# A change to a kernel

A Trainium2 kernel in raw Bass. Each change is traced through the code before it is run; then its result is given, and at the end why.

## The inputs

From the reference program:

~~~python
kernel_name = 'mk_gnn_ffn_d1_gnn_r8_1ae234'
~~~

The reference program's inputs, by name, type and shape:

~~~text
x: float32 [6250, 512]
src: int32 [100000]
dst: int32 [100000]
edge_attr_8: float32 [100000, 8]
L0_gnn_Wq: float32 [512, 512]
L0_gnn_bq: float32 [512]
L0_gnn_Wk: float32 [512, 512]
L0_gnn_bk: float32 [512]
L0_gnn_Wv: float32 [512, 512]
L0_gnn_bv: float32 [512]
L0_gnn_Wo: float32 [512, 512]
L0_gnn_bo: float32 [512]
L0_ffn_Wa: float32 [3, 160, 160]
L0_ffn_ba: float32 [3, 160]
L0_ffn_Ws: float32 [3, 160, 160]
L0_ffn_bs: float32 [3, 160]
~~~

## The kernel

This version passes the check below. Parts that the changes do not touch are left out, as marked.

~~~python
import concourse.bass as bass
from concourse import mybir
from contextlib import ExitStack
class Queue:
    def __init__(self, eng):
        self.eng, self.reached = eng, {}
    def wait_ge(self, sem, value):
        if value > self.reached.get(sem.name, 0):
            self.eng.wait_ge(sem, value)
            self.reached[sem.name] = value
def build(nc, x, src, dst, attr, wq, bq, wk, bk, wv, bv, wo, bo, waT, ba, wsT, bs, out):
    f32, i32 = mybir.dt.float32, mybir.dt.int32
    bf16, u16 = mybir.dt.bfloat16, mybir.dt.uint16
    ALU, ACT, AX = mybir.AluOpType, mybir.ActivationFunctionType, mybir.AxisListType
    N, E, D = 6250, 100000, 512
    W = 49
    TS = 782
    T = 832
    NB = T // 16
    NH = T // 8
    REC = 10
    YW = 520
    BIG = 1.0e30
    rows_of = [min(128, N - 128 * w) for w in range(W)]
    FULL = 127 * TS
    TAIL = E - FULL
    NCH = (TS + 7) // 8
    chn = [min(8, TS - 8 * c) for c in range(NCH)]
    NR = 8
    AHEAD = 4
    UNITS = 4 * W
    tn = [min(128, T - 128 * c) for c in range(7)]
    ctx = ExitStack()
    with ctx:
        def sb(name, shape, dt):
            return ctx.enter_context(nc.sbuf_tensor(name, shape, dt))
        def dram(name, shape, dt):
            return nc.dram_tensor(name, shape, dt, kind="Internal").ap()
        def sem(name):
            return ctx.enter_context(nc.semaphore(name))
        def sems(name, n):
            return [sem(f"{name}{i}") for i in range(n)]
        Qd = dram("q_scratch", (W * 128, D), f32)
        Kd = dram("k_scratch", (N, D), f32)
        Vd = dram("v_scratch", (N, YW), f32)
        recd = dram("rec_scratch", (128 * T, REC), f32)
        loTd = dram("lo_rows", (TS * 128,), bf16)
        srcTd = dram("src_rows", (TS * 128,), u16)
        loSd = dram("lo_sorted", (T * 128,), bf16)
        sfd = dram("seg_flags", (T * 128,), bf16)
        widd = dram("tile_window", (896,), i32)
        endd = dram("tile_ends", (2 * 896,), f32)
        R1 = sb("R1", [128, W * YW], f32)
        R2 = sb("R2", [128, T * REC], f32)
        R3 = sb("R3", [128, TS * REC], f32)
        rowR = sb("rowR", [128, 2, 2048], bf16)
        ident = sb("ident", [128, 128], f32)
        iotaF = sb("iotaF", [128, 128], f32)
        pidx = sb("pidx", [128, 1], f32)
        loS = sb("loS", [128, T], f32)
        dstS = sb("dstS", [128, T], i32)
        tAB = sb("tAB", [128, 2, T], f32)
        widr = sb("widr", [8, T], i32)
        small = sb("small", [128, 3376], f32)
# ... lines 65 to 68 left out
        PS = ctx.enter_context(nc.psum_tensor("banks", [128, 8 * 512], f32))
        BK = [PS[:, 512 * i:512 * i + 512] for i in range(8)]
        def carve(base, start=0):
            at = [start]
            def take(n, dt=f32):
                words = n if dt in (f32, i32) else (n + 1) // 2
                v = base[:, at[0]:at[0] + words]
                at[0] += words
                assert at[0] <= base.shape[1], (base.name, at[0])
                return v if dt == f32 else v.bitcast(dt)
            return take
        def bcast_last(ap, n, m):
            return ap.rearrange("p (t a) -> p t a", a=1).broadcast_to([128, n, m])
        a = carve(R1)
        iotaI = a(128).bitcast(i32)
# ... lines 84 to 89 left out
        Bs = a(1536, bf16)
        ar = carve(R2)
        Bt = [ar(3 * 48, bf16).rearrange("p (r n) -> p r n", r=3) for _ in range(2)]
        Bf = [ar(48) for _ in range(2)]
# ... lines 94 to 98 left out
        hiF = a(TS)
        inv = a(TS)
# ... lines 101 to 104 left out
        rec = R3[:, :].rearrange("p (t r) -> p t r", r=REC)
# ... lines 106 to 124 left out
        AT = [a2(8 * 128).rearrange("p (t n) -> p t n", n=128) for _ in range(3)]
        Cs = [a2(W * 9).rearrange("p (n t) -> p n t", t=9) for _ in range(3)]
        keep9 = a2(W * 9).rearrange("p (n t) -> p n t", t=9)
        GB = a2(8 * W).rearrange("p (t n) -> p t n", n=W)
# ... lines 129 to 131 left out
        ridx = small[:, 64:96].bitcast(i32).rearrange("p (a t) -> p a t", a=4)
# ... lines 133 to 142 left out
        OUTS = (Qd, Kd, Vd)
# ... lines 144 to 152 left out
        HB = (0, 7)
        GK = (1, 2, 6)
        s_iota = sem("s_iota")
        s_cv = sem("s_cv")
        s_v = sem("s_v")
        s_z = sem("s_z")
        s_src, s_dst, s_def, s_attr, s_wqkv = sem("s_src"), sem("s_dst"), sem("s_def"), sem("s_attr"), sem("s_wqkv")
        s_edge = sem("s_edge")
# ... lines 161 to 175 left out
        s_sc = sems("s_sc", 4)
# ... lines 177 to 191 left out
        def pv_unit(u):
            return divmod(u, 4)
        Qall = R1[:, 0:W * 512].rearrange("p (w n) -> p w n", n=512)
        L = R3[:, 0:T * 8].rearrange("p (b t h) -> p b t h", h=8, t=16)
# ... lines 196 to 208 left out
        s_rec, s_q, s_qz = sem("s_rec"), sem("s_q"), sem("s_qz")
# ... lines 210 to 214 left out
        KR = 16
# ... lines 216 to 219 left out
        ZB = c5(2 * 180).rearrange("p (k n) -> p k n", k=2)
        sfr = [c5(130, bf16) for _ in range(2)]
        Car = c5(2 * NB).rearrange("p (k b) -> p k b", k=2)
        QB = [PS[:, 1024 * i:1024 * i + 1024] for i in range(3)]
        s_r = sems("s_r", 2)
        s_sf = sems("s_sf", 2)
        s_k = sems("s_k", KR // 2)
# ... lines 227 to 234 left out
        VR = 16
        s_v2 = s_k + sems("s_v2", VR - KR // 2)
        v_base = [16 * T // (KR // 2) if i < KR // 2 else 0 for i in range(VR)]
        Vr = [b7(YW) for _ in range(VR)]
        ohTb = [small[:, 2048 + 512 * i:2560 + 512 * i].bitcast(bf16).rearrange("p (t n) -> p t n", n=128) for i in range(2)]
        EZ = c5(248)
        Yall = R1[:, :].rearrange("p (w n) -> p w n", n=YW)
        YB = [PS[:, 0:1024], PS[:, 1024:2048], PS[:, 2048:3072]]
        YP = 16
# ... lines 244 to 249 left out
        s_pvv, s_pva, s_yt, s_ya = sem("s_pvv"), sem("s_pva"), sem("s_yt"), sem("s_ya")
        def flat(ap):
            return ap.rearrange("p t h -> p (t h)")
        d = carve(R2)
        e_ = carve(R3)
        WoS = d(2048).rearrange("p (c n) -> p c n", c=4)
        XR = 8
        SR = 6
# ... lines 258 to 263 left out
        FT = e_(512, bf16)
# ... lines 265 to 267 left out
        G = (W + 1) // 2
# ... lines 269 to 274 left out
        def pair(g):
            return [w for w in (2 * g, 2 * g + 1) if w < W]
        def parts_of(w):
            return sc[w % SR][:, 144:180].bitcast(bf16)
        def wins(e, tag):
            return [e.alloc_register(f"{tag}{j}") for j in range(16)]
        block = ctx.enter_context(nc.Block())
        @block.sync
        def _(e):
            q = Queue(e)
            q.wait_ge(s_z, 1)
            for p0, p1 in ((0, 112), (112, 127)):
                e.dma_start(srcI[p0:p1, :], src[p0 * TS:p1 * TS].rearrange("(p t) -> p t", t=TS)).then_inc(s_src, 16)
            e.dma_start(srcI[127:128, 0:TAIL], src[FULL:E].rearrange("(p t) -> p t", p=1)).then_inc(s_src, 16)
            q.wait_ge(s_z, 2)
            for p0, p1 in ((0, 112), (112, 127)):
                e.dma_start(dstI[p0:p1, :], dst[p0 * TS:p1 * TS].rearrange("(p t) -> p t", t=TS)).then_inc(s_dst, 16)
            e.dma_start(dstI[127:128, 0:TAIL], dst[FULL:E].rearrange("(p t) -> p t", p=1)).then_inc(s_dst, 16)
            q.wait_ge(s_iota, 3)
            for p0, p1 in ((0, 112), (112, 127)):
                e.dma_start(at8[p0:p1, :], attr[p0 * TS:p1 * TS, :].rearrange("(p t) h -> p (t h)", t=TS)).then_inc(s_attr, 16)
            e.dma_start(at8[127:128, 0:TAIL * 8], attr[FULL:E, :].rearrange("(p t) h -> p (t h)", p=1)).then_inc(s_attr, 16)
            for n, w_ in enumerate((wq, wk, wv)):
                e.dma_start(W3[n], w_.rearrange("(c p) n -> p c n", p=128)).then_inc(s_wqkv, 16)
# ... lines 299 to 302 left out
            def load_x(w):
                n = rows_of[w]
                q.wait_ge(s_pt, w - 2)
                e.dma_start(xin[w % 3][0:n, :], x[128 * w:128 * w + n, :]).then_inc(s_x[w % 3], 16)
# ... lines 307 to 310 left out
                if part == 0:
                    if w + 3 < W:
                        load_x(w + 3)
                    return
                m = part - 1
                i = 3 * w + m
                n = rows_of[w]
                q.wait_ge(s_stv, i + 1)
                if m == 2:
                    q.wait_ge(s_cv, 10)
                e.dma_start(OUTS[m][128 * w:128 * w + n, :], stg[m][0:n, :]).then_inc(s_st[i % 3], 16)
            q.wait_ge(s_bias, 1)
            for w in range(3):
                load_x(w)
            for i, b_ in enumerate((bq, bk, bv)):
                e.dma_start(Bf[0][0:32, 16 * i:16 * i + 16], b_.rearrange("(p n) -> p n", n=16)).then_inc(s_bl, 16)
            e.dma_start(Bf[1][0:32, 0:16], bo.rearrange("(p n) -> p n", n=16)).then_inc(s_bl, 16)
            q.wait_ge(s_iota, 5)
            e.dma_start(recd.rearrange("(p a n) r -> p a (n r)", p=128, n=32),
                        defT.rearrange("p (a n) -> p a n", a=1).broadcast_to([128, T // 32, 32 * REC])).then_inc(s_def, 16)
            q.wait_ge(s_fwz, 6)
            def wload(to, of):
                e.dma_start(to, of, allow_slow_non_contiguous=True).then_inc(s_fw, 16)
            for pi_, (wT, bb) in enumerate(((waT, ba), (wsT, bs))):
                for k_, r_ in enumerate((0, 1, 35, 36)):
                    wload(W0[k_:k_ + 1, 128 * pi_:128 * pi_ + 128], wT[0, r_:r_ + 1, 0:128])
                    wload(W0[k_:k_ + 1, 256 + 32 * pi_:288 + 32 * pi_], wT[0, r_:r_ + 1, 128:160])
                W1 = (W1a, W1s)[pi_]
                wload(W1[:, 0:128], wT[1, 0:128, 0:128])
                wload(W1[:, 128 + 32 * pi_:160 + 32 * pi_], wT[1, 0:128, 128:160])
                wload(W1b[32 * pi_:32 * pi_ + 32, 128 * pi_:128 * pi_ + 128], wT[1, 128:160, 0:128])
                wload(W1b[32 * pi_:32 * pi_ + 32, 256 + 32 * pi_:288 + 32 * pi_], wT[1, 128:160, 128:160])
                wload(W2t[:, 4 * pi_ + 2 * pi_:4 * pi_ + 2 * pi_ + 2], wT[2, 0:128, 100:102])
                wload(W2t[32 * pi_:32 * pi_ + 32, 8 + 2 * pi_:10 + 2 * pi_], wT[2, 128:160, 100:102])
                for l in range(2):
                    wload(b01[:, 3 * l + pi_:3 * l + pi_ + 1], bb[l, 0:128].rearrange("(p a) -> p a", a=1))
                    wload(b01[32 * pi_:32 * pi_ + 32, 3 * l + 2:3 * l + 3], bb[l, 128:160].rearrange("(p a) -> p a", a=1))
# ... lines 348 to 363 left out
            def s_rows_of(c):
                n = chn[c]
                q.wait_ge(s_rows, 64)
                q.wait_ge(s_def, 16)
                q.wait_ge(s_at, 2 * (c - 3))
                e.dma_start(rowsL[c % 4][:, 0:128 * n], loTd[1024 * c:1024 * c + 128 * n]
                            .rearrange("(a n) -> a n", a=1).broadcast_to([128, 128 * n])).then_inc(s_rl[c % 4], 16)
                if c >= 3:
                    q.wait_ge(s_rank, rank_at[c - 3])
                e.dma_start(rowsS[c % 3][:, 0:128 * n], srcTd[1024 * c:1024 * c + 128 * n]
                            .rearrange("(a n) -> a n", a=1).broadcast_to([128, 128 * n])).then_inc(s_rs[c % 3], 16)
            s_rows_of(0)
            s_rows_of(1)
            s_rows_of(2)
            for c in range(NCH):
                if c + 3 < NCH:
                    s_rows_of(c + 3)
                for k in range(2):
                    if (c, k) in unit_s:
                        unit(unit_s[c, k])
            for c in range(NCH - 4, NCH):
                q.wait_ge(s_sc[c % 4], sc_at[c])
            q.wait_ge(s_pj, 3 * W)
            q.wait_ge(s_stv, 3 * W)
            q.wait_ge(s_ridx, NCH)
            q.wait_ge(s_rank, TS)
            e.dma_start(R2[:, :], recd.rearrange("(p t) r -> p (t r)", p=128)).then_inc(s_rec, 16)
            q.wait_ge(s_sfb, 7)
            for st, dd in ((loTb, loSd), (sfb, sfd)):
                e.dma_start(dd[0:768 * 128].rearrange("(c p n) -> p c n", p=128, n=128), st[:, 0:6, :]).then_inc(s_ss, 16)
                e.dma_start(dd[768 * 128:T * 128].rearrange("(p n) -> p n", n=128), st[0:64, 6, :]).then_inc(s_ss, 16)
            def rows2(b_):
                e.dma_start(rowR[:, b_ % 2, :], loSd[2048 * b_:2048 * b_ + 2048]
                            .rearrange("(a n) -> a n", a=1).broadcast_to([128, 2048])).then_inc(s_r[b_ % 2], 16)
            def flags(b_):
                e.dma_start(sfr[b_ % 2][:, 0:128], sfd[2048 * b_:2048 * b_ + 2048].rearrange("(t a n) -> t a n", a=1, n=128)
                            .broadcast_to([16, 8, 128])).then_inc(s_sf[b_ % 2], 16)
            q.wait_ge(s_ss, 64)
            q.wait_ge(s_at, 2 * NCH)
            rows2(0)
            rows2(1)
            q.wait_ge(s_sfb, 11)
            flags(0)
            flags(1)
            endk = endd.rearrange("(k c p) -> p k c", k=2, p=128)
# ... lines 409 to 435 left out
            def f_load(w):
                n = rows_of[w]
                q.wait_ge(s_out[w // 2 % 4], 32 * (w // XR))
                e.dma_start(xr[w % XR][0:n, :], x[128 * w:128 * w + n, :]).then_inc(s_xt[w // 2 % 4], 16)
            def f_store(w):
                n = rows_of[w]
                q.wait_ge(s_res, w + 1)
                q.wait_ge(s_xs, w + 1)
                e.dma_start(out[128 * w:128 * w + n, :], xr[w % XR][0:n, :]).then_inc(s_out[w // 2 % 4], 16)
            for w in range(XR):
                f_load(w)
            for g in range(G):
                if g:
                    for w in pair(g - 1):
                        f_store(w)
                    for w in pair(g + 3):
                        f_load(w)
            for w in pair(G - 1):
                f_store(w)
            for g in range(G - 4, G):
                q.wait_ge(s_out[g % 4], 32 * (g // 4) + 16 * len(pair(g)))
        @block.gpsimd
        def _(e):
            q = Queue(e)
            last_rec, last_node = e.alloc_register("last_rec"), e.alloc_register("last_node")
            e.reg_mov(last_rec, 128 * T - 1)
            e.reg_mov(last_node, N - 1)
            e.iota(iotaI, pattern=[[1, 128]], base=0, channel_multiplier=0).then_inc(s_iota, 1)
            e.iota(pI, pattern=[[0, 1]], base=0, channel_multiplier=1).then_inc(s_iota, 1)
            e.memset(R2[:, TAIL * 8:TS * 8], 0.0).then_inc(s_iota, 1)
            e.memset(defT, 0.0).then_inc(s_iota, 1)
            q.wait_ge(s_iota, 4)
            e.memset(defT.rearrange("p (t r) -> p t r", r=REC)[:, :, 8:9], -1.0).then_inc(s_iota, 1)
            for c in range(1, NCH, 10):
                n = chn[c]
                q.wait_ge(s_edge, 1)
                q.wait_ge(s_cv, 1)
                q.wait_ge(s_hist, c - NR + 1)
                for j in range(n):
                    ins = e.tensor_scalar(Bbf[c % NR][:, j // 2, :, j % 2], iotaF[:, 0:W], hiF[:, 8 * c + j:8 * c + j + 1], None, ALU.is_equal)
                ins.then_inc(s_hp, 1)
            e.iota(wI, pattern=[[128, 7]], base=0, channel_multiplier=1).then_inc(s_iota, 1)
            for c in range(NCH):
                q.wait_ge(s_bias, 1)
                q.wait_ge(s_def, 16)
                q.wait_ge(s_ridx, c + 1)
                for j in range(chn[c]):
                    e.indirect_dma_start(recd, bass.IndirectOffsetOnAxis(ap=ridx[:, c % 4, j:j + 1], axis=0), rec[:, 8 * c + j, :], None,
                                         bounds_check=last_rec, oob_is_err=False).then_inc(s_sc[c % 4], 16)
            q.wait_ge(s_loS, 2)
            q.wait_ge(s_L, 1)
            q.wait_ge(s_wb, 8)
            for i in range(3):
                q.wait_ge(s_st[i], 16 * W)
            q.wait_ge(s_pj, 3 * W)
            q.wait_ge(s_stv, 3 * W)
            for t in range(T):
                q.wait_ge(s_rd, t // 2 - KR // 2 + 1)
                e.indirect_dma_start(Kr[t // 2 % (KR // 2)][:, 512 * (t % 2):512 * (t % 2) + 512], None, Kd,
                                     bass.IndirectOffsetOnAxis(ap=dstS[:, t:t + 1], axis=0),
                                     bounds_check=last_node, oob_is_err=False).then_inc(s_k[t // 2 % (KR // 2)], 16)
            q.wait_ge(s_q1, T)
            e.memset(R1[:, 0:YP * YW], 0.0).then_inc(s_y0p, 1)
            for t in range(T):
                if t < VR:
                    q.wait_ge(s_rd, T // 2)
                q.wait_ge(s_yt, t - VR + 1)
                e.indirect_dma_start(Vr[t % VR], None, Vd, bass.IndirectOffsetOnAxis(ap=dstS[:, t:t + 1], axis=0),
                                     bounds_check=last_node, oob_is_err=False).then_inc(s_v2[t % VR], 16)
            def f_xs(w):
                n = rows_of[w]
                q.wait_ge(s_xn, w + 1)
                e.tensor_tensor(xr[w % XR][0:n, :], xr[w % XR][0:n, :], xn[w % 4][0:n, :], ALU.add).then_inc(s_xs, 1)
            for w in range(W):
                f_xs(w)
        @block.scalar
        def _(e):
            q = Queue(e)
            def unit(u):
                if u >= UNITS:
                    return
                w, part = pv_unit(u)
                if part == 0:
                    if w + 1 < W:
                        ln_root(w + 1)
                    n = rows_of[w]
                    q.wait_ge(s_pt, w + 1)
# ... lines 523 to 535 left out
            def ln_root(w):
                n, k = rows_of[w], w % 2
                q.wait_ge(s_ln, 3 * w + 3)
                e.activation(rs[0:n, k, 1:2], rs[0:n, k, 0:1], ACT.Sqrt).then_inc(s_lnq, 1)
            nabs = 0
            for c in range(NCH + AHEAD):
                if c == 9:
                    q.wait_ge(s_attr, 48)
                    e.copy(rec[:, :, 0:8], at8.rearrange("p (t h) -> p t h", h=8)).then_inc(s_bias, 1)
                if c == 32:
                    ln_root(0)
                if c < NCH and c % 6 == 2:
                    n = chn[c]
                    q.wait_ge(s_edge, 4)
                    q.wait_ge(s_cv, 9)
                    q.wait_ge(s_hist, c - NR + 1)
                    for j in range(n):
                        e.activation(Abf[c % NR][:, j // 2, :, j % 2], iotaF[:, :], ACT.Abs, bias=nlo0[:, 8 * c + j:8 * c + j + 1]).then_inc(s_habs, 1)
                    nabs += n
                    q.wait_ge(s_habs, nabs)
# ... lines 556 to 558 left out
            def s_at_of(c):
                n = chn[c]
                q.wait_ge(s_rl[c % 4], 16 * (c // 4 + 1))
                q.wait_ge(s_sg, c - 2)
                e.activation(AT[c % 3][:, 0:n, :], rowsL[c % 4][:, 0:128 * n].rearrange("p (t n) -> p t n", n=128),
                             ACT.Abs, bias=npidx[:, 0:1]).then_inc(s_at, 1)
                q.wait_ge(s_at, 2 * c + 1)
                e.activation(AT[c % 3][:, 0:n, :], AT[c % 3][:, 0:n, :], ACT.Relu, bias=one1[:, 0:1], scale=-1.0).then_inc(s_at, 1)
# ... lines 567 to 580 left out
            def load_q(w0, w1):
                e.dma_start(Qall[:, w0:w1, :], Qd[w0 * 128:w1 * 128, :].rearrange("(w p) n -> p w n", p=128)).then_inc(s_q, 16)
            for w0 in range(0, 32, 8):
                load_q(w0, w0 + 8)
            q.wait_ge(s_rec, 16)
            for c in range(NCH - 4, NCH):
                q.wait_ge(s_sc[c % 4], sc_at[c])
            e.copy(L, recS[:, :, :, 0:8]).then_inc(s_L, 1)
            load_q(32, 40)
# ... lines 590 to 606 left out
            def clear_some(i):
                zz = iotaF[:, 0:120].rearrange("p (a n) -> p a n", a=1).broadcast_to([128, 13, 120])
                w0 = YP + 3 * i
                q.wait_ge(s_q1, T)
                e.activation(R1[:, w0 * YW:(w0 + 3) * YW].rearrange("p (a n) -> p a n", n=120), zz, ACT.Copy, scale=0.0).then_inc(s_y0a, 1)
# ... lines 612 to 621 left out
            def p2_ex(b_):
                lh = flat(L[:, b_, :, :])
                q.wait_ge(s_dt, b_ + 1)
                e.activation(lh, BK[6][:, 128:256], ACT.Exp).then_inc(s_ex, 1)
            def p2_ohe(h_, i):
                bank = BK[7].bitcast(bf16).rearrange("p (t n) -> p t n", n=128)
                q.wait_ge(s_tv, h_ + 1)
                q.wait_ge(s_yt, 8 * h_ - 12 + 4 * i)
                q.wait_ge(s_car, 2)
                e.copy(oh[h_ % 2][:, 4 * i:4 * i + 4, :], bank[:, 4 * i:4 * i + 4, :]).then_inc(s_tve, 1)
            def heads(v, h0, h1_):
                return v[:, 65 * h0:65 * h1_].rearrange("p (h d) -> p h d", d=65)
            def p2_pva(t):
                ph = L[:, t // 16, t % 16, :]
                q.wait_ge(s_v2[t % VR], v_base[t % VR] + 16 * (t // VR + 1))
                q.wait_ge(s_ex, t // 16 + 1)
                for h in range(HA2, 8):
                    ins = e.activation(heads(Vr[t % VR], h, h + 1), heads(Vr[t % VR], h, h + 1), ACT.Copy, scale=ph[:, h:h + 1])
                ins.then_inc(s_pva, 1)
# ... lines 641 to 652 left out
            def f_yTe(w):
                n = rows_of[w]
                q.wait_ge(s_ft, w + 1)
                q.wait_ge(s_fo, w - 3)
                e.copy(yT[w % 4][:, :, 0:n], BK[0][:, :].rearrange("p (c n) -> p c n", c=4)[:, :, 0:n]).then_inc(s_yT, 1)
            def f_FT(g):
                FB = BK[3].bitcast(bf16)
                for i, w in enumerate(pair(g)):
                    n = rows_of[w]
                    v = FB[0:36, 256 * i:256 * i + 256].rearrange("p (q n) -> p q n", q=2)[:, :, 0:n]
                    o = FT[0:36, 256 * i:256 * i + 256].rearrange("p (q n) -> p q n", q=2)[:, :, 0:n]
                    q.wait_ge(s_fq, g + 1)
                    q.wait_ge(s_h1, 3 * g)
                    q.wait_ge(s_ftz, 1)
                    ins = e.copy(o, v)
                ins.then_inc(s_FT, 1)
            def f_h1r(g):
                C = 256 * len(pair(g))
                for k_, m_ in enumerate((128, 128, 64)):
                    q.wait_ge(s_h1, 3 * g + k_ + 1)
                    q.wait_ge(s_h2, 3 * g)
                    e.activation(h1[k_][0:m_, 0:C], BK[4 + k_][0:m_, 0:C], ACT.Relu, bias=b01[0:m_, k_:k_ + 1]).then_inc(s_h1r, 1)
            def f_h2r(g, k_):
                C = 256 * len(pair(g))
                m_ = 64 if k_ == 2 else 128
                q.wait_ge(s_h2, 3 * g + k_ + 1)
                q.wait_ge(s_h3, g)
                e.activation(h2[k_][0:m_, 0:C], BK[4 + k_][0:m_, 0:C], ACT.Relu, bias=b01[0:m_, 3 + k_:4 + k_]).then_inc(s_h2r, 1)
            def f_root(w):
                n, k = rows_of[w], w % 2
                q.wait_ge(s_l2e, w + 1)
                e.activation(rs[0:n, k, 1:2], rs[0:n, k, 0:1], ACT.Sqrt).then_inc(s_l2q, 1)
# ... lines 685 to 710 left out
        def _(e):
            q = Queue(e)
            nv = 0
            e.memset(srcI[:, TAIL:TS], 8191).then_inc(s_z, 1)
            e.memset(dstI[:, TAIL:TS], 0).then_inc(s_z, 1)
            q.wait_ge(s_iota, 1)
            e.tensor_copy(iotaF[:, :], iotaI).then_inc(s_cv, 1)
            q.wait_ge(s_iota, 2)
            e.tensor_copy(pidx[:, :], pI).then_inc(s_cv, 1)
            q.wait_ge(s_cv, 2)
            e.tensor_scalar(ident[:, :], iotaF[:, :], pidx[:, 0:1], None, ALU.is_equal).then_inc(s_cv, 1)
            e.tensor_scalar(low, iotaF[:, :], pidx[:, 0:1], None, ALU.is_lt).then_inc(s_cv, 1)
            e.tensor_scalar(upp, iotaF[:, :], pidx[:, 0:1], None, ALU.is_gt).then_inc(s_cv, 1)
            e.memset(onesf, 1.0).then_inc(s_cv, 1)
            e.memset(ones[:, :], 1.0).then_inc(s_cv, 1)
            e.tensor_scalar(npidx[:, :], pidx[:, 0:1], -1.0, None, ALU.mult).then_inc(s_cv, 1)
            e.memset(one1[:, :], 1.0).then_inc(s_cv, 1)
            for t_ in (W1a, W1s, W1b, W2t, b01, b2r):
                e.memset(t_, 0.0).then_inc(s_fwz, 1)
            q.wait_ge(s_src, 48)
            e.tensor_copy(srcF, srcI).then_inc(s_v, 1)
            e.tensor_scalar(tI, srcI, 7, None, ALU.logical_shift_right).then_inc(s_v, 1)
            nv += 2
            q.wait_ge(s_v, nv)
            e.tensor_copy(hiF, tI).then_inc(s_edge, 1)
            q.wait_ge(s_edge, 1)
            e.scalar_tensor_tensor(rec[:, :, 8:9].rearrange("p t a -> p (t a)"), hiF, -128.0, srcF, ALU.mult, ALU.add).then_inc(s_edge, 1)
            e.tensor_scalar(inv, hiF, 48.5, 1048576.0, ALU.is_gt, ALU.mult).then_inc(s_edge, 1)
            q.wait_ge(s_edge, 2)
            e.tensor_scalar(nlo0, rec[:, :, 8:9].rearrange("p t a -> p (t a)"), -1.0, None, ALU.mult).then_inc(s_edge, 1)
            e.tensor_copy(lo16, rec[:, :, 8:9].rearrange("p t a -> p (t a)")).then_inc(s_edge, 1)
            e.tensor_copy(hi16, hiF).then_inc(s_edge, 1)
            e.tensor_copy(ioX, iotaF[:, :].rearrange("p (g n r) -> p g n r", g=1, r=1).broadcast_to([128, 1, 128, 2])).then_inc(s_edge, 1)
            q.wait_ge(s_dst, 48)
            e.tensor_copy(rec[:, :, 9:10].bitcast(i32), dstI.rearrange("p (t a) -> p t a", a=1)).then_inc(s_edge, 1)
            for c in range(7):
                n = min(128, TS - 128 * c)
                q.wait_ge(s_tr, 2 * c + 2)
                e.tensor_copy(stl[0:n, c, :], BK[c % 2][0:n, 0:128]).then_inc(s_trv, 1)
                e.tensor_copy(stu[0:n, c, :], BK[c % 2][0:n, 128:256]).then_inc(s_trv, 1)
            def ln_stats(w):
                n, xt, k = rows_of[w], xin[w % 3], w % 2
                q.wait_ge(s_x[w % 3], 16 * (w // 3 + 1))
                e.bn_stats(st6[0:n, k, :], xt[0:n, :]).then_inc(s_ln, 1)
                q.wait_ge(s_ln, 3 * w + 1)
                e.bn_aggr(mv[0:n, k, :], st6[0:n, k, :]).then_inc(s_ln, 1)
                q.wait_ge(s_ln, 3 * w + 2)
                e.tensor_scalar(rs[0:n, k, 0:1], mv[0:n, k, 1:2], 1e-5, None, ALU.add).then_inc(s_ln, 1)
            def ln_out(w):
                nonlocal nv
                n, xt, k = rows_of[w], xin[w % 3], w % 2
                q.wait_ge(s_lnq, w + 1)
                e.reciprocal(rs[0:n, k, 0:1], rs[0:n, k, 1:2]).then_inc(s_v, 1)
                nv += 1
                q.wait_ge(s_v, nv)
                e.tensor_scalar(xt[0:n, :], xt[0:n, :], mv[0:n, k, 0:1], rs[0:n, k, 0:1], ALU.subtract, ALU.mult).then_inc(s_lnd, 1)
            def unit(u):
                if u >= UNITS:
                    return
                w, part = pv_unit(u)
                if part == 0 and w + 1 < W:
                    ln_stats(w + 1)
                if part == 1 and w + 1 < W:
                    ln_out(w + 1)
            def split_bias(k, n, bf, br, bt):
                e.tensor_copy(bt[0:32, 0, 0:n], bf[0:32, 0:n]).then_inc(s_bv, 1)
                q.wait_ge(s_bv, 4 * k + 1)
                e.tensor_tensor(br[0:32, 0:n], bf[0:32, 0:n], bt[0:32, 0, 0:n], ALU.subtract).then_inc(s_bv, 1)
                q.wait_ge(s_bv, 4 * k + 2)
                e.tensor_copy(bt[0:32, 1, 0:n], br[0:32, 0:n]).then_inc(s_bv, 1)
                q.wait_ge(s_bv, 4 * k + 3)
                e.tensor_tensor(bt[0:32, 2, 0:n], br[0:32, 0:n], bt[0:32, 1, 0:n], ALU.subtract).then_inc(s_bv, 1)
            def build_A(c, sm_):
                g = chn[c] // 2
                lo_c = lo16[:, 8 * c:8 * c + 2 * g].rearrange("p (g a r) -> p g a r", a=1, r=2).broadcast_to([128, g, 128, 2])
                e.tensor_tensor(Abf[c % NR][:, 0:g, :, :], lo_c, ioX.broadcast_to([128, g, 128, 2]), ALU.is_equal).then_inc(sm_, 1)
            def build_B(c, sm_):
                g = chn[c] // 2
                hi_c = hi16[:, 8 * c:8 * c + 2 * g].rearrange("p (g a r) -> p g a r", a=1, r=2).broadcast_to([128, g, W, 2])
                e.tensor_tensor(Bbf[c % NR][:, 0:g, :, :], hi_c, ioX[:, :, 0:W, :].broadcast_to([128, g, W, 2]), ALU.is_equal).then_inc(sm_, 1)
            for c in range(NCH + AHEAD):
# ... lines 792 to 799 left out
                if c < NCH:
                    q.wait_ge(s_hist, c - NR + 1)
                    q.wait_ge(s_edge, 7)
                    if c % 6 != 2:
                        build_A(c, s_hv)
# ... lines 805 to 812 left out
            q.wait_ge(s_htot, 2)
            e.tensor_scalar(sC, BK[1][:, 64:64 + W], 127.0, None, ALU.add).then_inc(s_v, 1)
            nv += 1
            q.wait_ge(s_v, nv)
            e.tensor_copy(sTi, sC).then_inc(s_v, 1)
            nv += 1
            q.wait_ge(s_v, nv)
            e.tensor_scalar(sTi, sTi, 7, None, ALU.logical_shift_right).then_inc(s_v, 1)
            nv += 1
            q.wait_ge(s_v, nv)
            e.tensor_scalar(sTf, sTi, 1.0, None, ALU.max).then_inc(s_v, 1)
            nv += 1
            q.wait_ge(s_v, nv)
# ... lines 826 to 848 left out
            q.wait_ge(s_v, nv)
            e.tensor_scalar(wI, wF, 48.0, None, ALU.min).then_inc(s_wid, 1)
            def s_ab_of(c):
                q.wait_ge(s_sh, c - NR + 1)
                q.wait_ge(s_psel, c - NR + 1)
                build_A(c, s_ab)
                build_B(c, s_ab)
# ... lines 856 to 873 left out
            def s_rank_of(c, j):
                t = 8 * c + j
                q.wait_ge(s_rs[c % 3], 16 * (c // 3 + 1))
                q.wait_ge(s_place, 7 * (c - 2) + 2)
                q.wait_ge(s_rank, t - 1)
                e.scalar_tensor_tensor(scr[j % 2], rowsS[c % 3][:, 128 * j:128 * j + 128], srcF[:, t:t + 1], low,
                                       ALU.is_equal, ALU.mult, accum_out=rank[:, c % 2, j:j + 1]).then_inc(s_rank, 1)
            def place(c, i):
# ... lines 882 to 889 left out
                elif i == 1:
                    q.wait_ge(s_place, 7 * c + 1)
                    e.tensor_reduce(psel[:, k, 0:n], GB[:, 0:n, :], AX.X, ALU.add).then_inc(s_psel, 1)
                elif i == 2:
                    q.wait_ge(s_psel, c + 1)
# ... lines 895 to 900 left out
                elif i == 4:
                    q.wait_ge(s_place, 7 * c + 3)
                    e.tensor_scalar(pi, pi, 7, None, ALU.logical_shift_right).then_inc(s_place, 1)
                elif i == 5:
                    q.wait_ge(s_place, 7 * c + 4)
# ... lines 906 to 909 left out
                elif i == 7:
                    q.wait_ge(s_place, 7 * c + 6)
                    e.tensor_tensor(av, af, inv[:, 8 * c:8 * c + n], ALU.add).then_inc(s_place, 1)
                else:
                    q.wait_ge(s_place, 7 * c + 7)
                    if c >= 4:
                        q.wait_ge(s_sc[c % 4], sc_at[c - 4])
                    e.scalar_tensor_tensor(ridx[:, c % 4, 0:n], bf_, float(T), av, ALU.mult, ALU.add).then_inc(s_ridx, 1)
            s_ab_of(0)
            s_ab_of(1)
# ... lines 920 to 957 left out
            e.tensor_copy(W0b[0:36, :], BK[7][0:36, 0:320]).then_inc(s_wb, 1)
            q.wait_ge(s_rec, 16)
            e.tensor_copy(loS[:, :], recT[:, :, 8]).then_inc(s_loS, 1)
            e.tensor_copy(dstS[:, :], recT[:, :, 9].bitcast(i32)).then_inc(s_loS, 1)
            for c in range(NCH - 4, NCH):
                q.wait_ge(s_sc[c % 4], sc_at[c])
            for c, n in enumerate(tn):
                q.wait_ge(s_lot, c + 1)
# ... lines 966 to 976 left out
            def p1_pr(i):
                q.wait_ge(s_q1, 2 * i + 2)
                q.wait_ge(s_k[i % (KR // 2)], 32 * (i // (KR // 2) + 1))
                e.tensor_tensor(Kr[i % (KR // 2)], QB[i % 3], Kr[i % (KR // 2)], ALU.mult).then_inc(s_pr, 1)
            def p1_rd(i):
                b_, k = i // 8, i // 8 % 2
                q.wait_ge(s_pr, i + 1)
                q.wait_ge(s_lb, b_ - 1)
                q.wait_ge(s_ss, 64)
                e.tensor_reduce(flat(Lr[k][:, 2 * (i % 8):2 * (i % 8) + 2, :]), Kr[i % (KR // 2)].rearrange("p (h d) -> p h d", d=64), AX.X, ALU.add).then_inc(s_rd, 1)
            def p1_lb(b_):
                q.wait_ge(s_rd, 8 * b_ + 8)
                q.wait_ge(s_L, 1)
                e.tensor_tensor(flat(L[:, b_, :, :]), flat(L[:, b_, :, :]), flat(Lr[b_ % 2]), ALU.add).then_inc(s_lb, 1)
            def p1_fwd(b_):
                q.wait_ge(s_lt, b_ + 1)
                q.wait_ge(s_sf[b_ % 2], 16 * (b_ // 2 + 1))
                q.wait_ge(s_ms, b_)
                q.wait_ge(s_ss, 64)
                e.tensor_tensor_scan(ZB[:, 0, b_:b_ + 128][:, ::-1], sfr[b_ % 2][:, 0:128], BK[7][:, 0:128],
                                     -BIG, ALU.add, ALU.max).then_inc(s_fs, 1)
            def p1_back(b_):
                q.wait_ge(s_fs, b_ + 1)
                q.wait_ge(s_idb, 3)
                e.tensor_tensor_scan(ZB[:, 1, b_:b_ + 128][:, ::-1], sfr[b_ % 2][:, 1:129][:, ::-1], ZB[:, 0, b_:b_ + 128],
                                     -BIG, ALU.add, ALU.max).then_inc(s_ms, 1)
# ... lines 1003 to 1051 left out
            def p2_ohT(h_):
                b_, i = h_ // 2, h_ % 2
                q.wait_ge(s_r[b_ % 2], 16 * (NB // 2 + b_ // 2 + 1))
                q.wait_ge(s_q1, T)
                q.wait_ge(s_tv, h_ - 1)
                q.wait_ge(s_car, 2)
                e.tensor_scalar(ohTb[i], rowR[:, b_ % 2, 1024 * i:1024 * i + 1024].rearrange("p (t n) -> p t n", n=128),
                                pidx[:, 0:1], None, ALU.is_equal).then_inc(s_oT, 1)
            q.wait_ge(s_q1, T)
            q.wait_ge(s_flag, 11)
# ... lines 1062 to 1081 left out
            def p2_fwd(b_):
                q.wait_ge(s_x2, b_ + 1)
                q.wait_ge(s_sf[b_ % 2], 16 * (NB // 2 + b_ // 2 + 1))
                q.wait_ge(s_z0, 8)
                q.wait_ge(s_m2, b_ - 1)
                e.tensor_tensor_scan(F2[b_ % 2], sfr[b_ % 2][:, 0:128], BK[6][:, 0:128],
                                     Car[:, 0, b_:b_ + 1], ALU.add, ALU.max).then_inc(s_f2, 1)
            def p2_back(b_):
                q.wait_ge(s_f2, b_ + 1)
                q.wait_ge(s_dt, b_ - 1)
                e.tensor_tensor_scan(D2[b_ % 2][:, ::-1], sfr[b_ % 2][:, 1:129][:, ::-1], F2[b_ % 2][:, ::-1],
                                     Car[:, 1, b_:b_ + 1], ALU.add, ALU.max).then_inc(s_m2, 1)
            def p2_less(b_):
                q.wait_ge(s_m2, b_ + 1)
                e.tensor_tensor(D2[b_ % 2], BK[6][:, 0:128], D2[b_ % 2], ALU.subtract).then_inc(s_d2, 1)
            def heads(v, h0, h1_):
                return v[:, 65 * h0:65 * h1_].rearrange("p (h d) -> p h d", d=65)
            def p2_pv(t):
                ph = L[:, t // 16, t % 16, :]
                q.wait_ge(s_v2[t % VR], v_base[t % VR] + 16 * (t // VR + 1))
                q.wait_ge(s_ex, t // 16 + 1)
                e.tensor_tensor(heads(Vr[t % VR], 0, HA2), heads(Vr[t % VR], 0, HA2),
                                ph[:, 0:HA2].rearrange("p (h a) -> p h a", a=1).broadcast_to([128, HA2, 65]), ALU.mult).then_inc(s_pvv, 1)
            def p2_ya(t):
                if t % 16 == 0:
                    e.reg_load(win, widr[0:1, t:t + 16])
                yw = Yall[:, bass.ds(e.snap(win[t % 16], min_val=0, max_val=W - 1), 1), :].rearrange("p a (q n) -> p (a q) n", q=2)
                q.wait_ge(s_yt, t + 1)
                q.wait_ge(s_ya, t)
                q.wait_ge(s_y0p, 1)
                if t >= YP:
                    q.wait_ge(s_y0a, (min(t, W - 1) - YP) // 3 + 1)
                e.tensor_tensor(yw, yw, YB[t % 3].rearrange("p (q n) -> p q n", q=2)[:, :, 0:260], ALU.add).then_inc(s_ya, 1)
# ... lines 1115 to 1133 left out
            e.memset(FT, 0.0).then_inc(s_ftz, 1)
            e.tensor_scalar(w16, iotaF[:, 0:16].rearrange("p (a n) -> p a n", a=1).broadcast_to([128, 4, 16]), -1.0, 16.0, ALU.mult, ALU.add).then_inc(s_ftz, 1)
            nfy = 0
            def f_y(w):
# ... lines 1138 to 1141 left out
                q.wait_ge(s_yn, w - 1)
                e.tensor_scalar(s[0:n, 0:8], y[:, :, 64], 1e-30, None, ALU.max).then_inc(s_fy, 1)
                nfy += 1
                q.wait_ge(s_fy, nfy)
# ... lines 1146 to 1151 left out
            def f_x1(w):
                n, k, xx = rows_of[w], w % 2, xr[w % XR]
                q.wait_ge(s_fo, w + 1)
                q.wait_ge(s_xt[w // 2 % 4], 32 * (w // XR) + 16 * len(pair(w // 2)))
                e.tensor_tensor(xx[0:n, :], xx[0:n, :], BK[1 + k][0:n, :], ALU.add).then_inc(s_x1, 1)
            def f_stats(ws):
# ... lines 1158 to 1166 left out
                for w in ws:
                    n, k = rows_of[w], w % 2
                    q.wait_ge(s_l2, 2 * (w - w % 2) + len(ws) + w % 2 + 1)
                    e.tensor_scalar(rs[0:n, k, 0:1], mv[0:n, k, 1:2], 1e-5, None, ALU.add).then_inc(s_l2e, 1)
            def f_feats(ws):
                nonlocal nv
                lo_, hi_ = ws[0], len(ws)
                def views(w):
                    n = rows_of[w]
                    s = sc[w % SR]
                    fv = s[0:n, 104:112].rearrange("p (q f) -> p q f", q=2)
                    fr = s[0:n, 180:188].rearrange("p (q f) -> p q f", q=2)
                    fb, frb = [v.rearrange("p q (a f) -> p q a f", a=1).broadcast_to([n, 2, 3, 4]) for v in (fv, fr)]
                    Gs = parts_of(w)[0:n].rearrange("p (q i j f) -> p q i j f", q=2, i=3, j=3)
                    return n, s, xn[w % 4], fv, fr, fb, frb, Gs
                def at_(i, w):
                    return 14 * lo_ + i * hi_ + (w - lo_) + 1
# ... lines 1184 to 1194 left out
                for w in ws:
# ... lines 1196 to 1198 left out
                    e.scalar_tensor_tensor(s[0:n, 32:96].rearrange("p (a n) -> p a n", a=4), xo[0:n, 16:80].rearrange("p (a n) -> p a n", a=4), 0.5,
                                           w16[0:n, :, :], ALU.is_gt, ALU.mult).then_inc(s_fl, 1)
                for w in ws:
                    n, s, xo, fv, fr, fb, frb, Gs = views(w)
                    e.tensor_scalar(s[0:n, 112:115], xo[0:n, 0:3], 0.5, None, ALU.is_gt).then_inc(s_fl, 1)
                for w in ws:
                    n, s, xo, fv, fr, fb, frb, Gs = views(w)
# ... lines 1206 to 1218 left out
                for w in ws:
                    n, s, xo, fv, fr, fb, frb, Gs = views(w)
                    q.wait_ge(s_fl, at_(5, w))
                    e.scalar_tensor_tensor(fv[:, :, 0:2].rearrange("p q f -> p f q"), s[0:n, 96:100].rearrange("p (f q) -> p f q", f=2), 0.0,
                                           s[0:n, 100:104].rearrange("p (f q) -> p f q", f=2), ALU.is_gt, ALU.mult).then_inc(s_fl, 1)
                for w in ws:
                    n, s, xo, fv, fr, fb, frb, Gs = views(w)
# ... lines 1226 to 1235 left out
                for w in ws:
                    n, s, xo, fv, fr, fb, frb, Gs = views(w)
                    q.wait_ge(s_fl, at_(10, w))
                    e.tensor_scalar(s[0:n, 118:119], s[0:n, 117:118], 2.0, None, ALU.mult).then_inc(s_gates, 1)
                for w in ws:
                    n, s, xo, fv, fr, fb, frb, Gs = views(w)
# ... lines 1242 to 1256 left out
            def f_posts(g):
                nonlocal nfz
                ws = pair(g)
                def views(i, w):
                    n, s = rows_of[w], sc[w % SR]
                    return n, s, s[0:n, 124:132].rearrange("p (q c) -> p q c", q=2)
# ... lines 1263 to 1270 left out
                for i, w in enumerate(ws):
                    n, s, r4 = views(i, w)
                    q.wait_ge(s_fz, base + i + 1)
                    e.tensor_scalar(r4[:, :, 2:4], r4[:, :, 2:4], s[0:n, 116:117], None, ALU.mult).then_inc(s_fz, 1)
                for i, w in enumerate(ws):
                    n, s, r4 = views(i, w)
# ... lines 1277 to 1292 left out
                for i, w in enumerate(ws):
                    n, s, r4 = views(i, w)
                    e.tensor_scalar(s[0:n, 32:33], r4[:, 1, 1:2], 0.5, s[0:n, 117:118], ALU.is_gt, ALU.mult).then_inc(s_fz, 1)
                nfz = base + 8 * m
                for i, w in enumerate(ws):
# ... lines 1298 to 1324 left out
        def _(e):
            q = Queue(e)
            for c in range(7):
                n = min(128, TS - 128 * c)
                q.wait_ge(s_edge, 2)
                q.wait_ge(s_cv, 3)
                q.wait_ge(s_trv, 2 * (c - 2) + 2)
                e.transpose(BK[c % 2][0:n, 0:128], loF[:, 128 * c:128 * c + n], ident[:, :]).then_inc(s_tr, 1)
                e.transpose(BK[c % 2][0:n, 128:256], srcF[:, 128 * c:128 * c + n], ident[:, :]).then_inc(s_tr, 1)
            def unit(u):
# ... lines 1335 to 1354 left out
                q.wait_ge(s_brow, 12 * 16)
                e.matmul(bank[0:n, :], ones[0:3, 0:n], Bs[0:3, 512 * m:512 * m + 512], start=False, stop=True).then_inc(s_pj, 1)
            q.wait_ge(s_trv, 14)
            for k_ in range(NCH):
# ... lines 1359 to 1370 left out
            def s_sh_of(c):
                n = chn[c]
                q.wait_ge(s_ab, 2 * c + 2)
                q.wait_ge(s_scan, c - 1)
                for j in range(n):
                    ins = e.matmul(BK[HB[c % 2]][:, 0:W * 9].rearrange("p (n t) -> p n t", t=9)[:, :, j + 1],
                                   Abf[c % NR][:, j // 2, :, j % 2], Bbf[c % NR][:, j // 2, :, j % 2], start=True, stop=True)
                ins.then_inc(s_sh, 1)
            def s_g_of(c):
                q.wait_ge(s_at, 2 * c + 2)
                q.wait_ge(s_scan, c + 1)
                q.wait_ge(s_psel, c - 2)
                q.wait_ge(s_wid, 1)
                for j in range(chn[c]):
                    ins = e.matmul(BK[GK[c % 3]][:, j * W:(j + 1) * W], AT[c % 3][:, j, :], Cs[c % 3][:, :, j], start=True, stop=True)
                ins.then_inc(s_sg, 1)
# ... lines 1387 to 1409 left out
            def p1_q(t):
                if t % 16 == 0:
                    e.reg_load(win, widr[0:1, t:t + 16])
                q.wait_ge(s_oh, 2 * (t // 8) + 2)
                q.wait_ge(s_pr, t // 2 - 2)
                q.wait_ge(s_q, 7 * 16)
                q.wait_ge(s_u2, 7)
                e.matmul(QB[t // 2 % 3][:, 512 * (t % 2):512 * (t % 2) + 512], ohT[(t // 8) % 2][:, t % 8, :],
                         Qall[:, bass.ds(e.snap(win[t % 16], min_val=0, max_val=W - 1), 1), :], start=True, stop=True).then_inc(s_q1, 1)
            def p1_x(b_):
                q.wait_ge(s_lb, b_ + 1)
                q.wait_ge(s_fs, b_)
                q.wait_ge(s_wb, 8)
                e.transpose(BK[7][:, 0:128], flat(L[:, b_, :, :]), ident[:, :]).then_inc(s_lt, 1)
# ... lines 1424 to 1429 left out
            def p2_x(b_):
                q.wait_ge(s_lb, b_ + 1)
                q.wait_ge(s_ex, b_)
                e.transpose(BK[6][:, 0:128], flat(L[:, b_, :, :]), ident[:, :]).then_inc(s_x2, 1)
# ... lines 1434 to 1446 left out
            def p2_t(b_):
                q.wait_ge(s_d2, b_ + 1)
                e.transpose(BK[6][:, 128:256], D2[b_ % 2], ident[:, :]).then_inc(s_dt, 1)
            def p2_oh(h_):
                bank = BK[7].bitcast(bf16)
                q.wait_ge(s_idb, 1)
                q.wait_ge(s_oT, h_ + 1)
                q.wait_ge(s_tve, 2 * h_)
                for j in range(8):
                    ins = e.transpose(bank[:, 128 * j:128 * j + 128], ohTb[h_ % 2][:, j, :], identb)
                ins.then_inc(s_tv, 1)
            def p2_yt(t):
                o = oh[(t // 8) % 2][:, t % 8, :]
                q.wait_ge(s_pvv, t + 1)
                q.wait_ge(s_pva, t + 1)
                q.wait_ge(s_tve, 2 * (t // 8) + 2)
                q.wait_ge(s_ya, t - 2)
                q.wait_ge(s_z0, 8)
                for i in range(2):
                    ins = e.matmul(YB[t % 3][:, 512 * i:512 * i + 260], o, Vr[t % VR][:, 260 * i:260 * i + 260], start=True, stop=True)
                ins.then_inc(s_yt, 1)
# ... lines 1468 to 1479 left out
            def f_yT(w, c0=0, c1=4):
                n, k = rows_of[w], w % 2
                q.wait_ge(s_yn, w + 1)
                q.wait_ge(s_yT, w)
                for c in range(c0, c1):
                    ins = e.transpose(BK[0][:, 128 * c:128 * c + n], yn[k][0:n, 128 * c:128 * c + 128], ident[0:n, 0:n])
                if c1 == 4:
                    ins.then_inc(s_ft, 1)
            def f_wo(w, c0=0, c1=5):
                n, k = rows_of[w], w % 2
                q.wait_ge(s_yT, w + 1)
                q.wait_ge(s_wo, 16)
                q.wait_ge(s_brow, 12 * 16)
                q.wait_ge(s_x1, w - 1)
                for c in range(c0, c1):
                    if c < 4:
                        e.matmul(BK[1 + k][0:n, :], yT[w % 4][:, c, 0:n], WoS[:, c, :], start=(c == 0), stop=False)
                    else:
                        e.matmul(BK[1 + k][0:n, :], ones[0:3, 0:n], boS[0:3, :], start=False, stop=True).then_inc(s_fo, 1)
            def f_fq(g):
                FB = BK[3].bitcast(bf16)
                ws = pair(g)
                for i, w in enumerate(ws):
                    n = rows_of[w]
                    q.wait_ge(s_parts, w + 1)
                    q.wait_ge(s_FT, g)
                    for h_ in range(2):
                        ins = e.transpose(FB[0:36, 256 * i + 128 * h_:256 * i + 128 * h_ + n], parts_of(w)[0:n, 36 * h_:36 * h_ + 36], identb[0:n, 0:n])
                ins.then_inc(s_fq, 1)
            def f_h1(g, k_):
                C = 256 * len(pair(g))
                c0, m_ = ((0, 128), (128, 128), (256, 64))[k_]
                q.wait_ge(s_FT, g + 1)
                q.wait_ge(s_h2r, 3 * (g - 1) + k_ + 1)
                e.matmul(BK[4 + k_][0:m_, 0:C], W0b[0:36, c0:c0 + m_], FT[0:36, 0:C], start=True, stop=True).then_inc(s_h1, 1)
            def f_h2(g, k_):
                C = 256 * len(pair(g))
                terms = (((W1a[:, 0:128], 0, 128), (W1b[0:64, 0:128], 2, 64)),
                         ((W1s[:, 0:128], 1, 128), (W1b[0:64, 128:256], 2, 64)),
                         ((W1a[:, 128:192], 0, 128), (W1s[:, 128:192], 1, 128), (W1b[0:64, 256:320], 2, 64)))[k_]
                m_ = 64 if k_ == 2 else 128
                q.wait_ge(s_h1r, 3 * g + 3)
                for i, (lw, hi_, kk) in enumerate(terms):
                    ins = e.matmul(BK[4 + k_][0:m_, 0:C], lw, h1[hi_][0:kk, 0:C], start=(i == 0), stop=(i == len(terms) - 1))
                ins.then_inc(s_h2, 1)
# ... lines 1525 to 1584 left out
_INS = ['x', 'src', 'dst', 'edge_attr_8', 'L0_gnn_Wq', 'L0_gnn_bq', 'L0_gnn_Wk', 'L0_gnn_bk', 'L0_gnn_Wv', 'L0_gnn_bv',
        'L0_gnn_Wo', 'L0_gnn_bo', 'L0_ffn_Wa', 'L0_ffn_ba', 'L0_ffn_Ws', 'L0_ffn_bs']
_OUTS = [((6250, 512), 'float32')]
def kernel(**inputs):
# ... lines 1589 to 1594 left out
    for name in _INS:
# ... lines 1596 to 1600 left out
        args.append(nc.dram_tensor(f"in_{name}_dram", a.shape, _mybir.dt.from_np(a.dtype), kind="ExternalInput").ap())
    for i, (shape, dtype) in enumerate(_OUTS):
        args.append(nc.dram_tensor(f"out_{i}_dram", shape, _mybir.dt.from_np(_np.dtype(dtype)), kind="ExternalOutput").ap())
# ... lines 1604 to 1607 left out
~~~

## The check

Each version is built for the chip and then run in the instruction-level simulator with its race detector on. The run must end, and the outputs must be finite and agree with the reference within bounds. A version can fail by a data race, a semaphore race, a deadlock, NaN or inf, wrong values, a read of memory that it has not written, or a refusal by the build. The simulator fills memory that was never written with NaN and refuses most reads of bytes that still belong to an earlier tile. The race detector takes semaphore waits and drains, with what follows from them, as order. Queue order serves between TensorE's matmuls and transposes, except in the row-tile case below; on another engine it does not order a compute instruction's write after an earlier compute instruction's read, whatever the distance. It also counts as data races, when nothing orders them, two engines on one PSUM bank and 32-partition quadrant, reads included; two matmuls from different row tiles of one tiling mode into one bank and quadrant; and two Pool instructions in which different Q7 cores both read or both write the same 16 partitions, the cores being counted from each operand's start partition. A wait on an engine's compute instruction covers its earlier compute instructions. Most reads of SBUF or PSUM bytes last written under another tensor's name are refused, padding included.

## Change 1, to the kernel above

~~~diff
--- before.py
+++ after.py
@@ -43,7 +43,7 @@
         Qd = dram("q_scratch", (W * 128, D), f32)
         Kd = dram("k_scratch", (N, D), f32)
         Vd = dram("v_scratch", (N, YW), f32)
-        recd = dram("rec_scratch", (128 * T, REC), f32)
+        recd = dram("rec_scratch", (128 * T + 1, REC), f32)
         loTd = dram("lo_rows", (TS * 128,), bf16)
         srcTd = dram("src_rows", (TS * 128,), u16)
         loSd = dram("lo_sorted", (T * 128,), bf16)
@@ -326,7 +326,7 @@
                 e.dma_start(Bf[0][0:32, 16 * i:16 * i + 16], b_.rearrange("(p n) -> p n", n=16)).then_inc(s_bl, 16)
             e.dma_start(Bf[1][0:32, 0:16], bo.rearrange("(p n) -> p n", n=16)).then_inc(s_bl, 16)
             q.wait_ge(s_iota, 5)
-            e.dma_start(recd.rearrange("(p a n) r -> p a (n r)", p=128, n=32),
+            e.dma_start(recd[0:128 * T, :].rearrange("(p a n) r -> p a (n r)", p=128, n=32),
                         defT.rearrange("p (a n) -> p a n", a=1).broadcast_to([128, T // 32, 32 * REC])).then_inc(s_def, 16)
             q.wait_ge(s_fwz, 6)
             def wload(to, of):
@@ -387,7 +387,7 @@
             q.wait_ge(s_stv, 3 * W)
             q.wait_ge(s_ridx, NCH)
             q.wait_ge(s_rank, TS)
-            e.dma_start(R2[:, :], recd.rearrange("(p t) r -> p (t r)", p=128)).then_inc(s_rec, 16)
+            e.dma_start(R2[:, :], recd[0:128 * T, :].rearrange("(p t) r -> p (t r)", p=128)).then_inc(s_rec, 16)
             q.wait_ge(s_sfb, 7)
             for st, dd in ((loTb, loSd), (sfb, sfd)):
                 e.dma_start(dd[0:768 * 128].rearrange("(c p n) -> p c n", p=128, n=128), st[:, 0:6, :]).then_inc(s_ss, 16)
@@ -457,9 +457,6 @@
         @block.gpsimd
         def _(e):
             q = Queue(e)
-            last_rec, last_node = e.alloc_register("last_rec"), e.alloc_register("last_node")
-            e.reg_mov(last_rec, 128 * T - 1)
-            e.reg_mov(last_node, N - 1)
             e.iota(iotaI, pattern=[[1, 128]], base=0, channel_multiplier=0).then_inc(s_iota, 1)
             e.iota(pI, pattern=[[0, 1]], base=0, channel_multiplier=1).then_inc(s_iota, 1)
             e.memset(R2[:, TAIL * 8:TS * 8], 0.0).then_inc(s_iota, 1)
@@ -480,8 +477,7 @@
                 q.wait_ge(s_def, 16)
                 q.wait_ge(s_ridx, c + 1)
                 for j in range(chn[c]):
-                    e.indirect_dma_start(recd, bass.IndirectOffsetOnAxis(ap=ridx[:, c % 4, j:j + 1], axis=0), rec[:, 8 * c + j, :], None,
-                                         bounds_check=last_rec, oob_is_err=False).then_inc(s_sc[c % 4], 16)
+                    e.indirect_dma_start(recd, bass.IndirectOffsetOnAxis(ap=ridx[:, c % 4, j:j + 1], axis=0), rec[:, 8 * c + j, :], None).then_inc(s_sc[c % 4], 16)
             q.wait_ge(s_loS, 2)
             q.wait_ge(s_L, 1)
             q.wait_ge(s_wb, 8)
@@ -492,16 +488,14 @@
             for t in range(T):
                 q.wait_ge(s_rd, t // 2 - KR // 2 + 1)
                 e.indirect_dma_start(Kr[t // 2 % (KR // 2)][:, 512 * (t % 2):512 * (t % 2) + 512], None, Kd,
-                                     bass.IndirectOffsetOnAxis(ap=dstS[:, t:t + 1], axis=0),
-                                     bounds_check=last_node, oob_is_err=False).then_inc(s_k[t // 2 % (KR // 2)], 16)
+                                     bass.IndirectOffsetOnAxis(ap=dstS[:, t:t + 1], axis=0)).then_inc(s_k[t // 2 % (KR // 2)], 16)
             q.wait_ge(s_q1, T)
             e.memset(R1[:, 0:YP * YW], 0.0).then_inc(s_y0p, 1)
             for t in range(T):
                 if t < VR:
                     q.wait_ge(s_rd, T // 2)
                 q.wait_ge(s_yt, t - VR + 1)
-                e.indirect_dma_start(Vr[t % VR], None, Vd, bass.IndirectOffsetOnAxis(ap=dstS[:, t:t + 1], axis=0),
-                                     bounds_check=last_node, oob_is_err=False).then_inc(s_v2[t % VR], 16)
+                e.indirect_dma_start(Vr[t % VR], None, Vd, bass.IndirectOffsetOnAxis(ap=dstS[:, t:t + 1], axis=0)).then_inc(s_v2[t % VR], 16)
             def f_xs(w):
                 n = rows_of[w]
                 q.wait_ge(s_xn, w + 1)
@@ -735,7 +729,7 @@
             e.tensor_copy(hiF, tI).then_inc(s_edge, 1)
             q.wait_ge(s_edge, 1)
             e.scalar_tensor_tensor(rec[:, :, 8:9].rearrange("p t a -> p (t a)"), hiF, -128.0, srcF, ALU.mult, ALU.add).then_inc(s_edge, 1)
-            e.tensor_scalar(inv, hiF, 48.5, 1048576.0, ALU.is_gt, ALU.mult).then_inc(s_edge, 1)
+            e.tensor_scalar(inv, hiF, 48.5, 128.0 * T, ALU.is_gt, ALU.mult).then_inc(s_edge, 1)
             q.wait_ge(s_edge, 2)
             e.tensor_scalar(nlo0, rec[:, :, 8:9].rearrange("p t a -> p (t a)"), -1.0, None, ALU.mult).then_inc(s_edge, 1)
             e.tensor_copy(lo16, rec[:, :, 8:9].rearrange("p t a -> p (t a)")).then_inc(s_edge, 1)
~~~

### Trace

1. The diff, hunk by hunk.
 - `recd` grows from 128*T = 106496 rows to 106497 rows of 10 f32, in DRAM.
 - The default fill on the sync queue now writes `recd[0:128 * T, :]`; it increments s_def.
 - The reload into R2 now reads `recd[0:128 * T, :]`; it increments s_rec.
 - The registers last_rec and last_node and their two reg_mov go.
 - The scatter into `recd` loses bounds_check and oob_is_err; s_sc stays.
 - The K gather and V gather lose their bounds checks; s_k and s_v2 stay.
 - `inv` becomes 128.0*T for hiF > 48.5, instead of 1048576.

2. The two sliced DMAs. `recd[0:128 * T, :]` with p=128, n=32 gives a = 106496/(128*32) = 26 = T // 32, the broadcast count of the source. The reload gives 128 partitions of 832*10 = 8320 words, the width of R2. Row 106496 is neither filled nor reloaded, so its content never reaches an output. Both shapes close.

3. The removed registers. Do other printed lines use last_rec or last_node? On gpsimd the only uses are the three indirect DMAs, and all three are edited. No wait goes with the removed lines: s_bias, s_def, s_ridx, s_rd, s_yt and s_q1 all stand.

4. K and V gathers: can an index leave 0..6249? `dstS` is copied from `recT[:, :, 9]` bitcast to i32 after s_rec. A slot that no edge fills holds the default record: `e.memset(defT, 0.0)`, then -1.0 only at column 8. Column 9 is therefore bits 0, index 0. A filled slot holds dst, a node number. Kd and Vd have N rows. Padding edges carry dst 0 by the memset, and their records are not reloaded. The gathers stay in bounds, and their destinations still wait for s_rd and s_yt. This place closes.

5. Which edges are padding? FULL = 127*782 = 99314 and TAIL = 686. `e.memset(srcI[:, TAIL:TS], 8191)` remains in force only on partition 127, because partitions 0 to 126 are loaded over the full width. So there are 96 padding edges, partition 127 of columns 686 to 781, one per column. For them srcF = 8191, hiF = 8191 >> 7 = 63, lo = 127, and inv = 106496.0.

6. What index do they get? Before, any position plus 1048576 was above last_rec, and the write was dropped. Now the index must be at most 106496, so the other terms must be zero. The window one-hot compares hi16 = 63 with columns 0..48: a zero row. GB is reduced into psel; the line that forms GB is left out, but a product with this one-hot would make psel zero. The rank counts equal src in the column under `low`, iotaF < pidx. No real edge in the column has 8191, and row 127 does not count itself, so rank = 0.

7. With position 0, the shift gives 0 and the printed last stage is `scalar_tensor_tensor(ridx[...], bf_, float(T), av, ALU.mult, ALU.add)` with av = af + inv. The result is 0*832 + 0 + 106496 = 106496, exact in fp32. The largest legal row of the enlarged tensor is 106496. It is in bounds, assuming the unseen lines of place do what the printed ones imply. No printed line shows an out-of-bounds access.

8. Every padding edge therefore has the same index. Is the destination still written once? Take the scatter loop. Chunk 84 covers columns 672..679 and has no padding. Chunk 85 covers 680..687: its trips j=6 and j=7 are columns 686 and 687. Both are indirect DMAs that write the 40 bytes of row 106496 from partition 127. Middle trip, chunk 90: columns 720..727, eight DMAs, each with one write to that row. Last chunk 97: chn = 6, columns 776..781, six more.

9. What orders DMA 686 before DMA 687? The waits at the head of a chunk are s_bias, s_def and `q.wait_ge(s_ridx, c + 1)`. Inside `for j in range(chn[c])` there is none. Each DMA adds 16 to s_sc[1], but nobody waits between j=6 and j=7. The Queue helper emits no wait without a call.

10. Can the order come from being issued on one Pool queue? The Trainium skill's page on DMA says that two DMAs through the same engine are not ordered: an earlier one is guaranteed to have finished reading, not writing, and nothing at all orders DMAs across the 16 engines. By that page the ordering a kernel author has is the completion semaphore. So the two writes to row 106496 overlap without order.

11. Is there an order between chunks? Place waits for `s_sc[c % 4]` at sc_at[c-4] before rewriting ridx for chunk c, so chunk 89 follows chunk 85. Chunks 85 and 86 have different semaphores and may overlap. That adds more unordered pairs, but step 9 already has pairs inside one chunk.

12. Is the pair harmless because both writes look alike? The source records differ at least in storage, and the attr part is whatever at8 holds there: `e.memset(R2[:, TAIL * 8:TS * 8], 0.0)`, which gives zeros. The bytes are probably equal and never read, so values are not at risk. A race is nevertheless counted by accesses, not by values.

13. Did the earlier version have this pair? Real edges get unique positions, and padding writes were dropped by `bounds_check=last_rec`. Its 782 scatters overlapped only in time, at distinct rows. A detector that sees actual rows accepts that version and not this one; a detector that skipped indirect destinations would accept both. That is the uncertain point.

14. Weighing. Values, shapes, gather bounds and the enlarged scatter bound hold on the printed lines, with place partly unseen. The fault found is write against write on DRAM row 106496, first between columns 686 and 687 in chunk 85, present on every schedule. The forecast is a data race, with a real chance of a pass if the detector does not follow scatter indices.

Verdict before the run: it fails with a data race (chance of passing: 35 in 100).

### Result

The version failed with a data race.

~~~text
RaceCondition: Single-core race (core 0)
WRITE(rec_scratch) without proper synchronization with prior op WRITE(rec_scratch) that updates s_sc1 to 2800, but this WRITE only waited on s_sc1 >= 2688. Both are SDMA packets (numbered per (queue, engine) ring, over the whole run, in the order their producers registered them): prior is packet #686 on SWDGE queue 0 (qPoolDynamic) engine 15; current is packet #687 on SWDGE queue 0 (qPoolDynamic) engine 15: same ring (engine 15), but no packet from #686 up to (not including) #687 carries DMB or WB, and a bit on the later packet itself orders nothing before it. Remedy: DMB or WB on the earlier  [cut]
Prior Instruction I-3822 :  PL DMACopy out=[dt.float32@rec_scratch_set:[[10, 106497], [1, 10]]] in=[dt.float32@R3_set+6860:[[7820, 128], [1, 10]], dt.int32@small_set+78:[[3376, 128], [1, 1]], R[Pool_last_index_3820]] queue=qPoolDynamic mode=Copy oob_is_err=True cce_op=AluOpType.bypass single_packet=False ant_dge_precooked=False  update:S[s_sc1]+=16
Current Instruction I-3825 :  PL DMACopy out=[dt.float32@rec_scratch_set:[[10, 106497], [1, 10]]] in=[dt.float32@R3_set+6870:[[7820, 128], [1, 10]], dt.int32@small_set+79:[[3376, 128], [1, 1]], R[Pool_last_index_3823]] queue=qPoolDynamic mode=Copy oob_is_err=True cce_op=AluOpType.bypass single_packet=False ant_dge_precooked=False  update:S[s_sc1]+=16
~~~

## Trying a fix

Step 9 found it. On s_sc1, 2688 is the 168 scatters of chunks 1 to 81; 2800 is 175, so packets #686 and #687 are j=6 and j=7 of chunk 85, sources R3+6860 and +6870. Both hit row 106496; each padding column needs its own spare row.

~~~diff
--- before.py
+++ after.py
@@ -44,5 +44,5 @@
         Kd = dram("k_scratch", (N, D), f32)
         Vd = dram("v_scratch", (N, YW), f32)
-        recd = dram("rec_scratch", (128 * T + 1, REC), f32)
+        recd = dram("rec_scratch", (128 * T + TS - TAIL, REC), f32)
         loTd = dram("lo_rows", (TS * 128,), bf16)
         srcTd = dram("src_rows", (TS * 128,), u16)
@@ -730,5 +730,7 @@
             q.wait_ge(s_edge, 1)
             e.scalar_tensor_tensor(rec[:, :, 8:9].rearrange("p t a -> p (t a)"), hiF, -128.0, srcF, ALU.mult, ALU.add).then_inc(s_edge, 1)
-            e.tensor_scalar(inv, hiF, 48.5, 128.0 * T, ALU.is_gt, ALU.mult).then_inc(s_edge, 1)
+            q.wait_ge(s_cv, 3)
+            e.memset(inv[:, 0:TAIL], 0.0)
+            e.tensor_scalar(inv[:, TAIL:TS], iotaF[:, 0:TS - TAIL], 128.0 * T, ident[:, 127:128], ALU.add, ALU.mult).then_inc(s_edge, 1)
             q.wait_ge(s_edge, 2)
             e.tensor_scalar(nlo0, rec[:, :, 8:9].rearrange("p t a -> p (t a)"), -1.0, None, ALU.mult).then_inc(s_edge, 1)
~~~

Column 127 of ident is 1 only on partition 127, so its 96 padding edges get rows 106496 to 106591, one each, exact in fp32, and every other inv is 0. The s_edge count is unchanged, and the later wait covers the memset. The risk is in the left-out lines of place, which likely keep padding positions at 0, and in an unseen user of inv. The removed bounds checks could also expose a second fault, but a pass is likely. Chance of passing: 87 in 100.

The patched version passed the check.

The pass shows that distinct spare rows end the write pair, though nothing was run on a chip. The patch cures the fault for the check and keeps the checks removed. It gives up the `hiF` test: `inv` now picks padding by partition 127 and column. "chunks 1 to 81" is every fourth chunk, 1, 5, ..., 81. That place keeps padding positions at 0 is a guess at left-out lines.

## Why change 1 failed

A ring gives no order between two writes, as the message and the Trainium skill's page on DMA both have it; a wait on the completion semaphore does. Before the change `bounds_check=last_rec` dropped every padding write, so none met another. On a chip the shared row would likely do no harm (not run): its records hold the same bytes, and `recd[0:128 * T, :]` never reads it back.

On a chip. Only the checker objects to this; by the code and the pages no harm to the result on a chip follows (not run).

The trace in hindsight. The forecast was right. Steps 8 to 10 decided it, and they hold. Step 7 rested on left-out lines of `place` and on the unprinted GB line; the colliding pair bears out that both columns shared a row. Step 13's doubt, whether the detector follows scatter indices, is settled: the output pattern is common to all scatters, yet the real edges' scatters are not reported, and the patched version, with one row per padding edge, passes. Step 12 stopped at "probably equal"; the printed memsets give equal bytes, provided that `at8` starts at the first word of R2, whose line is left out.

To carry over. When a scatter's bounds check is replaced by a spare row for dropped entries, count how many entries reach that row and look for a completion wait or an explicit drain on Pool between their DMAs; without either, a shared row makes them unordered writes to the same bytes. No wait fits between two entries of one DMA; there separate rows, or a bounds check that drops the entries, serve.
